# A change to a kernel

A Trainium2 kernel in Tile. Each change is traced through the code before it is run; then its result is given, and at the end why.

## The inputs

The reference program's inputs, by name, type and shape:

~~~text
L0_attn_x: float32 [2, 2048, 256]
L0_attn_Wq: float32 [256, 256]
L0_attn_Wk: float32 [256, 256]
L0_attn_Wv: float32 [256, 512]
L0_attn_Wg: float32 [256, 512]
L0_attn_Wgk1: float32 [256, 16]
L0_attn_Wgk2: float32 [16, 256]
L0_attn_bgk2: float32 [256]
L0_attn_Wo: float32 [512, 256]
L0_attn_g_norm_weight: float32 [128]
L0_ffn_Wr: float32 [256, 8]
L0_ffn_W1: float32 [8, 256, 384]
L0_ffn_W2: float32 [8, 384, 256]
L0_ffn_W3: float32 [8, 256, 384]
L1_attn_ln_gamma: float32 [256]
L1_attn_ln_beta: float32 [256]
L1_attn_W_in: float32 [256, 1024]
L1_attn_conv_w: float32 [512, 1, 4]
L1_attn_conv_b: float32 [512]
L1_attn_A_log: float32 [16]
L1_attn_B_mat: float32 [16, 512]
L1_attn_C_mat: float32 [512, 16]
L1_attn_D_vec: float32 [512]
L1_attn_Wd: float32 [512, 512]
L1_attn_bd: float32 [512]
L1_attn_W_out: float32 [512, 256]
L1_ffn_Wq: float32 [2048, 256]
L1_ffn_keys: float32 [8, 128, 2, 128]
L1_ffn_W_in: float32 [512, 256]
L1_ffn_W_out: float32 [256, 512]
L1_ffn_in_a: float32 [4096, 256]
L1_ffn_in_b: float32 [4096, 512]
L1_ffn_out_a: float32 [4096, 512]
L1_ffn_out_b: float32 [4096, 256]
L2_attn_W_ret: float32 [256, 256]
L2_attn_b_ret: float32 [256]
L2_attn_ln1_scale: float32 [256]
L2_attn_ln1_bias: float32 [256]
L2_attn_W1: float32 [256, 1024]
L2_attn_b1: float32 [1024]
L2_attn_W2: float32 [1024, 256]
L2_attn_b2: float32 [256]
L2_attn_ln2_scale: float32 [256]
L2_attn_ln2_bias: float32 [256]
L2_ffn_k0: bool [512, 1024]
L2_ffn_k1: bool [1024, 1024]
L2_ffn_k2: bool [1024, 256]
L2_ffn_s0: float32 []
L2_ffn_s1: float32 []
L2_ffn_s2: float32 []
L3_attn_q_proj_weight: float32 [256, 256]
L3_attn_k_proj_weight: float32 [256, 256]
L3_attn_v_proj_weight: float32 [256, 256]
L3_attn_o_proj_weight: float32 [256, 256]
L3_ffn_theta: float32 [256, 256]
L3_ffn_phi: float32 [256, 256]
L3_ffn_theta_noise: float32 [256, 256]
L3_ffn_phi_noise: float32 [256, 256]
~~~

## The kernel

This version passes the check below. Parts that the changes do not touch are left out, as marked.

~~~python
from contextlib import ExitStack
import concourse.bass as bass
import concourse.tile as tile
from concourse import mybir
from concourse._compat import with_exitstack
F32 = mybir.dt.float32
U32 = mybir.dt.uint32
U8 = mybir.dt.uint8
BF16 = mybir.dt.bfloat16
AF = mybir.ActivationFunctionType
ALU = mybir.AluOpType
AX = mybir.AxisListType
P = 128
B, S, D = 2, 2048, 256
T = B * S
NT = T // P
EPS = 1e-5
LEVELS = (64, 32, 16, 8, 4, 2, 1)
# ... lines 19 to 24 stand in the diff
                  ("b_ret", 2), ("b1", 8)):
    PP[_name] = _at
    _at += _n
NPP = _at
ROW = {}
_at = 0
for _name, _n in (("gnw", 128), ("ln1s", 256), ("ln1b", 256), ("b2", 256), ("ln2s", 256),
                  ("ln2b", 256), ("s", 3)):
# ... lines 33 to 40 stand in the diff
    n = len(pairs)
    for i, (lhsT, rhs) in enumerate(pairs):
        nc.tensor.matmul(out, lhsT, rhs, start=(i == 0), stop=(i == n - 1))
def norm(g, pool, src, dst, nt):
    nc = g.nc
    st = pool.tile([P, nt, 6], F32, name="ln_st", tag="ln_st")
    mv = pool.tile([P, nt, 2], F32, name="ln_mv", tag="ln_mv")
    for i in range(nt):
        nc.vector.bn_stats(st[:, i, :], src[:, i, :])
        nc.vector.bn_aggr(mv[:, i, :], st[:, i, :])
    rs = pool.tile([P, nt], F32, name="ln_rs", tag="ln_rs")
    nc.scalar.activation(rs, mv[:, :, 1], AF.Sqrt, bias=g.eps)
    nc.vector.reciprocal(rs, rs)
    for i in range(nt):
        nc.vector.tensor_scalar(dst[:, i, :], src[:, i, :], mv[:, i, 0:1], rs[:, i : i + 1],
                                ALU.subtract, ALU.mult)
def turn(g, src, dst, nt, scale=None, bias=None):
    nc = g.nc
    for c in range(2):
        ps = g.psum()
        for i in range(nt):
            nc.tensor.transpose(ps[:, i * P : (i + 1) * P], src[:, i, c * P : (c + 1) * P], g.ident)
        if scale is not None:
            nc.vector.tensor_scalar(dst[:, c, :], ps[:, : nt * P], scale[:, c : c + 1],
                                    bias[:, c : c + 1], ALU.mult, ALU.add)
        elif c == 0:
            nc.scalar.copy(dst[:, c, :], ps[:, : nt * P])
        else:
            nc.vector.tensor_copy(dst[:, c, :], ps[:, : nt * P])
def wload(g, name, cols, src):
# ... lines 71 to 322 stand in the diff
    nt = TB // P
    with ExitStack() as es:
        wp = es.enter_context(tc.tile_pool(name="l1a", bufs=1))
        wk = es.enter_context(tc.tile_pool(name="l1b", bufs=1))
        bt = wp.tile([P, 4, 16], F32, name="bt")
        nc.sync.dma_start(bt, a["l1_bt"])
        ct = wp.tile([16, 512], F32, name="ct")
        nc.sync.dma_start(ct, a["l1_ct"])
        na = wp.tile([16, 1], F32, name="na")
        nc.sync.dma_start(na, a["l1_alog"])
        nc.scalar.activation(na, na, AF.Exp)
        nc.vector.tensor_scalar(na, na, -1.0, None, ALU.mult)
        inv = wp.tile([P, 16], F32, name="inv")
        nc.vector.memset(inv, 1.0 / 512)
        wi = wload(g, "l1_wi", 2048, a["l1_wi"]).rearrange("p (k n) -> p k n", k=2)
        wd = wload(g, "l1_wd", 2048, a["l1_wd"]).rearrange("p (k n) -> p k n", k=4)
        wc = wload(g, "l1_wc", 2048, a["l1_wc"])
        wout = wc[:, 0:1024].rearrange("p (k n) -> p k n", k=4)
        fwi = wc[:, 1024:2048].rearrange("p (k n) -> p k n", k=2)
        wq = [wload(g, f"l1_wq{p}", 2048, a["l1_wq"][p]).rearrange("p (k n) -> p k n", k=2) for p in range(2)]
        keys = wload(g, "l1_keys", 2048, a["l1_keys"]).rearrange("p (m n) -> p m n", m=16)
        fwo = wload(g, "l1_fwo", 1024, a["l1_fwo"])[:, :1024].rearrange("p (k n) -> p k n", k=4)
# ... lines 345 to 347 left out
        for b in range(B):
            prev_xr = prev_hs = None
            for blk in range(S // TB):
                tok = b * S + blk * TB
                ti = tok // P
                xb = g.x[:, ti : ti + nt, :]
                xt = g.xT[:, :, tok : tok + TB]
                xn = wk.tile([P, nt, D], F32, name="xn1", tag="xn1", bufs=2)
# ... lines 356 to 379 left out
                xs = wk.tile([P, 4, TB], F32, name="xs", tag="xs")
# ... lines 381 to 389 left out
                la = wk.tile([P, 4, TB], F32, name="la1", tag="la1")
                for m2 in range(2):
                    ps = g.psum()
                    for i in range(2):
# ... lines 394 to 396 left out
                        nc.scalar.activation(la[:, m, :], ps[:, i * TB : (i + 1) * TB], AF.Abs,
                                             bias=pcol("bd", m))
# ... lines 399 to 407 left out
                pd = g.psum()
# ... lines 409 to 425 left out
                        nc.vector.scalar_tensor_tensor(xs[:, m, :], xs[:, m, :], pcol("D", m),
                                                       ps[:, i * TB : (i + 1) * TB], ALU.mult, ALU.add)
# ... lines 428 to 436 left out
def layer1_ffn(g, a, wk, xn, xt, xb, wq, keys, fwi, fwo, nt, TB):
# ... lines 438 to 441 left out
        ps = g.psum()
# ... lines 443 to 448 left out
        ps = g.psum()
# ... lines 450 to 464 left out
    for j in range(nt):
# ... lines 466 to 471 left out
        for h in range(8):
            G = wk.tile([P, 768], F32, name="G1", tag="G1", bufs=5)
# ... lines 474 to 479 left out
        ps = g.psum()
# ... lines 481 to 488 left out
        for h in range(8):
            G = wk.tile([P, 768], F32, name="G1", tag="G1", bufs=5)
# ... lines 491 to 495 left out
def layer2_attn(g, tc, a):
    nc = g.nc
    TB = 512
    nt = 4
    def row(name):
# ... lines 501 to 503 left out
    with ExitStack() as es:
        wk = es.enter_context(tc.tile_pool(name="l2a", bufs=1))
        wr = wload(g, "l2_wr", 512, a["l2_wr"])[:, :512].rearrange("p (k n) -> p k n", k=2)
        w1 = wload(g, "l2_w1", 2048, a["l2_w1"]).rearrange("p (k n) -> p k n", k=2)
        w2 = wload(g, "l2_w2", 2048, a["l2_w2"]).rearrange("p (k n) -> p k n", k=8)
# ... lines 509 to 565 left out
    TB = 512
    with ExitStack() as es:
        wk = es.enter_context(tc.tile_pool(name="l2b", bufs=1))
# ... lines 569 to 581 left out
        w1 = [wsl[k // 2][:, (k % 2) * 1024 : (k % 2 + 1) * 1024] for k in range(8)]
        w2 = wsl[4].rearrange("p (k n) -> p k n", k=8)
# ... lines 584 to 615 left out
    th = pool.tile([P, 4, 512], F32, name="th")
# ... lines 617 to 631 left out
def layer3_ffn(g, tc, a):
    nc = g.nc
    with ExitStack() as es:
        wk = es.enter_context(tc.tile_pool(name="l3f", bufs=2))
        cs = wk.tile([P, 2, 512], F32, name="cs", bufs=1)
        with tc.tile_pool(name="l3p", bufs=1) as pw:
# ... lines 638 to 653 left out
def layer3_attn(g, tc, a, out):
    nc = g.nc
    NQ = S // P
    with ExitStack() as es:
        wk = es.enter_context(tc.tile_pool(name="l3a", bufs=2))
# ... lines 659 to 662 left out
        wo = g.w3b[:, 1024:2048].rearrange("p (h n) -> p h n", h=4)
        sel = g.cst[:, CST["sel"] : CST["sel"] + P]
        one16 = g.cst[:, CST["one16"] : CST["one16"] + 1]
# ... lines 666 to 668 left out
        nc.vector.tensor_copy(mkb, g.cst[:, CST["maskq"] : CST["maskq"] + P])
# ... lines 670 to 686 left out
        def project(n8):
            G = Group()
# ... lines 689 to 693 left out
            def qk(n, w, k, st):
                def go():
                    dst = G.kT if w else G.qT
                    if k == 0:
                        st["ps"] = v_tile()
                    c = w * 512 + G.hg * P
                    nc.tensor.matmul(st["ps"], wqk[:, k, c : c + P],
                                     g.xT[:, k, G.b * S + n * 512 : G.b * S + (n + 1) * 512],
                                     start=(k == 0), stop=(k == 1))
                    if k == 1:
                        nc.scalar.activation(dst[:, n * 512 : (n + 1) * 512], st["ps"], AF.Identity,
                                             bias=one16 if w else 0.0)
# ... lines 706 to 710 left out
                        st["ps"] = v_tile()
# ... lines 712 to 728 left out
        def greatest(G, fill):
# ... lines 730 to 732 left out
            for qi in range(NQ):
                nk = (qi + 1) * P
                for ch in range((nk + 511) // 512):
# ... lines 736 to 738 left out
                    two = [s_tile(), s_tile()]
# ... lines 740 to 757 left out
        def fold(G, mp, n):
            mn = mns[n % 2]
            st = {}
            def one():
                nc.vector.tensor_reduce(mn.rearrange("p t (j e) -> p t j e", e=32)[:, :, :, 16],
                                        mp[:, 4 * n : 4 * n + 4], AX.X, ALU.min)
            def two():
                st["ps"] = v_tile()
                for i in range(4):
                    nc.tensor.transpose(st["ps"][:, i * P : (i + 1) * P], mn[:, i, :], g.ident)
            def three():
                qv = G.qT[:, n * 512 : (n + 1) * 512]
                nc.vector.tensor_tensor(qv, qv, st["ps"], ALU.add)
# ... lines 771 to 775 left out
        def divide(G, qb, av, out_pieces, direct):
# ... lines 777 to 780 left out
                st["ps"] = v_tile()
# ... lines 782 to 786 left out
            def prod(i2):
                def go():
                    ps = v_tile()
                    for i in range(2):
                        ii = 2 * i2 + i
# ... lines 792 to 804 left out
        def exponentials(G, late, direct):
# ... lines 806 to 810 left out
            for qb, kt, first, last in units:
                c0 = max(0, kt - 4 * qb) * P
                two = [s_tile(), s_tile()]
# ... lines 814 to 841 left out
        with tc.manual_schedule():
# ... lines 843 to 846 left out
            for n8 in range(8):
# ... lines 848 to 854 left out
                G = nxt
# ... lines 856 to 858 left out
def four_layers(ctx: ExitStack, tc: tile.TileContext, a, out):
    nc = tc.nc
    g = Ctx()
    g.nc = nc
    keep = ctx.enter_context(tc.tile_pool(name="keep", bufs=1))
    g.cst = keep.tile([P, NCST], F32, name="cst")
    nc.sync.dma_start(g.cst, a["cst"])
    g.ident = g.cst[:, 0:P]
    g.x = keep.tile([P, NT, D], F32, name="x")
    g.xT = keep.tile([P, 2, T], F32, name="xT")
    xin = a["x"].rearrange("b (n p) d -> p (b n) d", p=P)
    for n in range(8):
        nc.scalar.dma_start(g.x[:, 4 * n : 4 * n + 4, :], xin[:, 4 * n : 4 * n + 4, :])
    g.rows = keep.tile([P, NROW], F32, name="rows")
    nc.scalar.dma_start(g.rows, a["rows"].to_broadcast([P, NROW]))
    g.pp = keep.tile([P, NPP], F32, name="pp")
    nc.scalar.dma_start(g.pp, a["pp"])
    g.eps = keep.tile([P, 1], F32, name="eps")
# ... lines 877 to 887 stand in the diff
        w3 = ctx.enter_context(tc.tile_pool(name="w3", bufs=1))
        g.w3a = w3.tile([P, 2048], F32, name="w3a")
        nc.sync.dma_start(g.w3a, a["l3_wqk"])
        g.w3b = w3.tile([P, 2048], F32, name="w3b")
        nc.sync.dma_start(g.w3b, a["l3_wvo"])
        layer3_ffn(g, tc, a)
    layer3_attn(g, tc, a, out.rearrange("b (n p) d -> p (b n) d", p=P))
def _layout(v):
    import numpy as np
    def km(w):
        k, n = w.shape
        return np.ascontiguousarray(w.reshape(k // P, P, n).transpose(1, 0, 2).reshape(P, -1))
    def cat(*ws):
        return np.concatenate(ws, axis=1)
    def pc(x):
        return x.reshape(-1, P).T
    def heads(w):
        o = np.zeros((w.shape[0], 16, 32), w.dtype)
        o[:, :, :16] = w.reshape(w.shape[0], 16, 16)
        return o.reshape(w.shape[0], 512)
    f = np.float32
    i = np.arange(P)
# ... lines 910 to 919 stand in the diff
        cst8[:, n * 64 : (n + 1) * 64] = (i[:, None] // (2 * m) == c[None, :] // m) & (i[:, None] % (2 * m) < m)
    cst8[:, 7 * 64 :] = np.eye(P, dtype=bool)
    d = {"x": v["L0_attn_x"], "cst": cst, "cst8": cst8}
    d["l0_wA"] = km(cat(v["L0_attn_Wq"], v["L0_attn_Wk"], v["L0_attn_Wv"]))
    d["l0_wB"] = cat(km(v["L0_attn_Wg"]), km(v["L0_attn_Wo"]))
# ... lines 925 to 932 stand in the diff
    d["l1_bt"] = km(v["L1_attn_B_mat"].T).reshape(P, 4, 16)
    d["l1_ct"] = v["L1_attn_C_mat"].T
    d["l1_alog"] = v["L1_attn_A_log"].reshape(16, 1)
    wq = v["L1_ffn_Wq"].T
    d["l1_wq"] = np.stack([km(wq[:, :1024]), km(wq[:, 1024:])])
    d["l1_keys"] = v["L1_ffn_keys"].transpose(3, 2, 0, 1).reshape(P, -1)
    d["l1_fwo"] = km(v["L1_ffn_W_out"].T)
    d["tab_in"] = cat(v["L1_ffn_in_a"], v["L1_ffn_in_b"])
    d["tab_out"] = cat(v["L1_ffn_out_a"], v["L1_ffn_out_b"])
    d["l2_wr"] = km(v["L2_attn_W_ret"])
    d["l2_w1"] = km(v["L2_attn_W1"])
    d["l2_w2"] = km(v["L2_attn_W2"])
    k0, k1, k2 = (v[f"L2_ffn_k{n}"] for n in range(3))
    d["l2_k0"] = np.stack([km(k0[:256]), km(k0[256:])], axis=1)
    d["l2_k12"] = np.stack([km(k1[256 * q : 256 * (q + 1)]) for q in range(4)] + [km(k2)])
    d["l3_wqk"] = km(cat(heads(v["L3_attn_q_proj_weight"].T), heads(v["L3_attn_k_proj_weight"].T)))
    d["l3_wvo"] = cat(km(heads(v["L3_attn_v_proj_weight"].T)), km(heads(v["L3_attn_o_proj_weight"]).T))
    d["l3_th"] = np.stack([km(v["L3_ffn_" + n]) for n in ("theta", "theta_noise", "phi", "phi_noise")], axis=1)
    d["pp"] = cat(pc(v["L1_attn_ln_gamma"]), pc(v["L1_attn_ln_beta"]),
# ... lines 952 to 954 left out
    d["rows"] = np.concatenate(
        [v["L0_attn_g_norm_weight"], v["L2_attn_ln1_scale"], v["L2_attn_ln1_bias"], v["L2_attn_b2"],
         v["L2_attn_ln2_scale"], v["L2_attn_ln2_bias"]]
        + [np.reshape(v[f"L2_ffn_s{n}"], (1,)) for n in range(3)])[None]
# ... lines 959 to 975 left out
~~~

## The check

Each version is built for the chip and then run in the instruction-level simulator with its race detector on. The run must end, and the outputs must be finite and agree with the reference within bounds. A version can fail by a data race, a semaphore race, a deadlock, NaN or inf, wrong values, a read of memory that it has not written, or a refusal by the build. The simulator fills memory that was never written with NaN and refuses most reads of bytes that still belong to an earlier tile. Tile gives a tile its slot at its first write; tiles of one tag take their slots in the order in which the code first writes them, while other ready work may be reordered; a deadlock over slots is found when the kernel is built.

## Change 1, to the kernel above

~~~diff
--- before.py
+++ after.py
@@ -19,6 +19,9 @@
 NEG = -1e30
 TINY = 2.0 ** -116
 SLOT = 2048
+TB0 = 256
+MB = 256
+NBLK = 2 * T // MB + 7
 PP = {}
 _at = 0
 for _name, _n in (("gamma", 2), ("beta", 2), ("conv_w", 16), ("conv_b", 4), ("D", 4), ("bd", 4),
@@ -33,8 +36,9 @@
     ROW[_name] = _at
     _at += _n
 NROW = _at
-CST = {"ident": 0, "maskq": 128, "maskk": 256, "sel": 384, "one16": 512, "iota8": 513}
-NCST = 521
+CST = {"ident": 0, "maskq": 128, "tri": 256, "sel": 384, "one16": 512, "iota8": 513, "iotab": 521,
+       "iotap": 560}
+NCST = 561
 class Ctx:
     pass
 def mm(nc, out, pairs):
@@ -71,252 +75,340 @@
     t = g.w.tile([P, SLOT], F32, name=name, tag="w")
     g.nc.sync.dma_start(t[:, :cols], src)
     return t
-def layer0_attn(g, tc, a):
-    nc = g.nc
-    TB = 256
-    nch = TB // P
+def layer0(g, tc, a):
+    nc = g.nc
+    xgd = tc.dram_tile([NBLK * MB, D], F32, name="xgd")
+    yd = tc.dram_tile([NBLK * MB, D], F32, name="yd")
     with ExitStack() as es:
-        wp = es.enter_context(tc.tile_pool(name="gla1", bufs=1))
-        wk = es.enter_context(tc.tile_pool(name="gla2", bufs=2))
-        wA = wload(g, "l0_wA", 2048, a["l0_wA"]).rearrange("p (k n) -> p k n", k=2)
-        wB = wload(g, "l0_wB", 2048, a["l0_wB"])
-        wg = wB[:, 0:1024].rearrange("p (k n) -> p k n", k=2)
-        wo = wB[:, 1024:2048].rearrange("p (h n) -> p h n", h=4)
-        gk1 = wp.tile([P, 2, 16], F32, name="gk1")
-        nc.sync.dma_start(gk1, a["l0_gk1"])
-        gk2 = wp.tile([17, 256], F32, name="gk2")
-        nc.sync.dma_start(gk2, a["l0_gk2"])
-        lm = wp.tile([P, 7 * 64 + P], U8, name="lm")
-        nc.sync.dma_start(lm, a["cst8"])
-        cm = wp.tile([P, 2 * TB], F32, name="cm")
-        nc.vector.memset(cm, 1.0)
-        nc.vector.memset(cm.rearrange("p (n m) -> p n m", m=P)[:, :, 0:1], 0.0)
-        gnw = g.rows[:, ROW["gnw"] : ROW["gnw"] + P]
-        ATs = []
-        for i in range(2):
-            t = wp.tile([P, 2, 2 * nch, P], F32, name=f"AT{i}")
-            nc.gpsimd.memset(t, 0.0)
-            ATs.append(t)
-        for b in range(B):
-            St = wk.tile([P, 2, P], F32, name="St", tag="St", bufs=4)
-            nc.vector.memset(St, 0.0)
-            for blk in range(S // TB):
-                tok = b * S + blk * TB
-                ti = tok // P
-                AT = ATs[blk % 2]
-                xt = g.xT[:, :, tok : tok + TB]
-                if blk % 2 == 0:
-                    first_norm(g, wk, ti)
-                qT = wk.tile([P, 2, TB], F32, name="qT", tag="qT")
-                kT = wk.tile([P, 2, TB], F32, name="kT", tag="kT")
-                for dst, off in ((qT, 0), (kT, 256)):
-                    ps = g.psum()
-                    for c in range(2):
-                        mm(nc, ps[:, c * TB : (c + 1) * TB],
-                           [(wA[:, k, off + c * P : off + (c + 1) * P], xt[:, k, :]) for k in range(2)])
-                    if off == 0:
-                        nc.scalar.activation(dst.rearrange("p c n -> p (c n)"), ps, AF.Copy, scale=0.125)
-                    else:
-                        nc.vector.tensor_copy(dst.rearrange("p c n -> p (c n)"), ps)
-                v = wp.tile([P, nch, 512], F32, name="v", tag="v", bufs=1)
-                sg = wp.tile([P, nch, 512], F32, name="sg", tag="sg", bufs=1)
-                for i in range(nch):
-                    ps = g.psum()
-                    mm(nc, ps, [(xt[:, k, i * P : (i + 1) * P], wA[:, k, 512:1024]) for k in range(2)])
-                    nc.vector.tensor_copy(v[:, i, :], ps)
-                    ps = g.psum()
-                    mm(nc, ps, [(xt[:, k, i * P : (i + 1) * P], wg[:, k, :]) for k in range(2)])
-                    nc.scalar.activation(sg[:, i, :], ps, AF.Silu)
-                sg3 = sg.rearrange("p i (h d) -> p (i h) d", d=P)
-                nc.gpsimd.tensor_tensor(sg3, sg3, gnw.unsqueeze(1).to_broadcast([P, 4 * nch, P]), ALU.mult)
-                ps = g.psum()
-                mm(nc, ps[0:16, 0:TB], [(gk1[:, k, :], xt[:, k, :]) for k in range(2)])
-                z1 = wk.tile([17, TB], F32, name="z1", tag="z1")
-                nc.gpsimd.memset(z1, 1.0)
-                nc.vector.tensor_copy(z1[0:16, :], ps[0:16, 0:TB])
-                pz = g.psum()
-                for c in range(2):
-                    mm(nc, pz[:, c * TB : (c + 1) * TB], [(gk2[:, c * P : (c + 1) * P], z1)])
-                la = wk.tile([P, 2 * TB], F32, name="la", tag="la", bufs=1)
-                nc.scalar.activation(la, pz, AF.Abs)
-                nc.scalar.activation(la, la, AF.Exp, scale=-1.0)
-                lr = wk.tile([P, 2 * TB], F32, name="lr", tag="E")
-                nc.vector.tensor_scalar(lr, la, 1.0, 1.0, ALU.add, ALU.subtract)
-                nc.gpsimd.tensor_tensor(lr, la, lr, ALU.subtract)
-                nc.scalar.activation(la, la, AF.Ln, bias=g.one)
-                nc.gpsimd.tensor_tensor(la, la, lr, ALU.add)
-                nc.vector.scalar_tensor_tensor(la, pz, 0.0, la, ALU.min, ALU.subtract)
-                G = wk.tile([P, 2 * TB], F32, name="G", tag="G")
-                nc.vector.tensor_tensor_scan(G, cm, la, 0.0, ALU.mult, ALU.add)
-                eG = wk.tile([P, 2, TB], F32, name="eG", tag="eG")
-                nc.scalar.activation(eG.rearrange("p c n -> p (c n)"), G, AF.Exp, scale=1.0 / 16)
-                qh = wk.tile([P, 2, TB], F32, name="qh", tag="qh")
-                nc.vector.tensor_tensor(qh, qT, eG, ALU.mult)
-                kh = wk.tile([P, 2, TB], F32, name="kh", tag="kh", bufs=1)
-                kh3 = kh.rearrange("p c (i m) -> p (c i) m", m=P)
-                G3 = G.rearrange("p (n m) -> p n m", m=P)
-                nc.vector.tensor_tensor(kh3, G3[:, :, P - 1 : P].to_broadcast([P, 2 * nch, P]), G3, ALU.subtract)
-                nc.scalar.activation(kh, kh, AF.Exp, scale=1.0 / 16)
-                nc.gpsimd.tensor_tensor(kh, kh, kT, ALU.mult)
-                ps = g.psum()
-                for c in range(2):
-                    for i in range(nch):
-                        n = c * nch + i
-                        nc.tensor.transpose(ps[:, n * P : (n + 1) * P], kh[:, c, i * P : (i + 1) * P], g.ident)
-                ks = wk.tile([P, 2, nch, P], F32, name="ks", tag="ks", bufs=1)
-                nc.scalar.copy(ks.rearrange("p c i d -> p (c i d)"), ps)
-                pd = g.psum()
-                for c in range(2):
-                    for i in range(nch):
-                        n = c * nch + i
-                        for r in range(2):
-                            nc.tensor.matmul(pd[r * 64 : (r + 1) * 64, n * P : (n + 1) * P],
-                                             ks[:, c, i, r * 64 : (r + 1) * 64],
-                                             v[:, i, (2 * c + r) * P : (2 * c + r + 1) * P],
-                                             start=True, stop=True)
-                states = [St]
-                for i in range(nch):
-                    Sn = wk.tile([P, 2, P], F32, name="St", tag="St", bufs=4)
-                    for c in range(2):
-                        n = c * nch + i
-                        nc.vector.scalar_tensor_tensor(
-                            Sn[:, c, :], St[:, c, :], eG[:, c, (i + 1) * P - 1 : (i + 1) * P],
-                            pd[:, n * P : (n + 1) * P], ALU.mult, ALU.add)
-                    St = Sn
-                    states.append(Sn)
-                for li, m in enumerate(LEVELS):
-                    nb = 2 * TB // (2 * m)
-                    Gv = G.rearrange("p (n t m) -> p n t m", t=2, m=m)
-                    ref = Gv[:, :, 0, m - 1 : m].to_broadcast([P, nb, m])
-                    E = wk.tile([P, 2 * TB], F32, name="E", tag="E")
-                    Ev = E.rearrange("p (n t m) -> p n t m", t=2, m=m)
-                    nc.vector.tensor_tensor(Ev[:, :, 0, :], ref, Gv[:, :, 0, :], ALU.subtract)
-                    nc.vector.tensor_tensor(Ev[:, :, 1, :], Gv[:, :, 1, :], ref, ALU.subtract)
-                    nc.scalar.activation(E, E, AF.Exp, scale=1.0 / 16)
-                    qt = wk.tile([P, TB], F32, name="qt", tag="qt")
-                    qv = qT.rearrange("p c n -> p (c n)").rearrange("p (n t m) -> p n t m", t=2, m=m)
-                    nc.vector.tensor_tensor(qt.rearrange("p (n m) -> p n m", m=m), qv[:, :, 1, :],
-                                            Ev[:, :, 1, :], ALU.mult)
-                    nc.gpsimd.tensor_tensor(E, E, kT.rearrange("p c n -> p (c n)"), ALU.mult)
-                    for r in range(2):
-                        ps = g.psum()
-                        for n in range(2 * nch):
-                            nc.tensor.matmul(ps[:, n * 64 : (n + 1) * 64],
-                                             E[r * 64 : (r + 1) * 64, n * P : (n + 1) * P],
-                                             qt[r * 64 : (r + 1) * 64, n * 64 : (n + 1) * 64],
-                                             start=True, stop=True)
-                        nc.vector.copy_predicated(
-                            AT[:, r].rearrange("p e (n t m) -> p e n t m", t=2, m=m)[:, :, :, 1, :],
-                            lm[:, li * 64 : (li + 1) * 64].unsqueeze(1).to_broadcast([P, 2 * nch, 64])
-                            .rearrange("p e (n m) -> p e n m", m=m),
-                            ps[:, : 2 * nch * 64].rearrange("p (e n m) -> p e n m", e=2 * nch, m=m))
-                for r in range(2):
-                    ps = g.psum()
-                    for c in range(2):
-                        for i in range(nch):
-                            n = c * nch + i
-                            nc.tensor.matmul(ps[:, n * P : (n + 1) * P],
-                                             kT[r * 64 : (r + 1) * 64, c, i * P : (i + 1) * P],
-                                             qT[r * 64 : (r + 1) * 64, c, i * P : (i + 1) * P],
-                                             start=True, stop=True)
-                    nc.vector.copy_predicated(
-                        AT[:, r], lm[:, 7 * 64 :].unsqueeze(1).to_broadcast([P, 2 * nch, P]),
-                        ps.rearrange("p (e m) -> p e m", m=P))
-                o = wk.tile([P, nch, 4, P], F32, name="o", tag="o", bufs=1)
-                for i in range(nch):
-                    for r in range(2):
-                        ps = g.psum()
-                        for c in range(2):
-                            h = 2 * c + r
-                            nc.tensor.matmul(ps[:, c * P : (c + 1) * P], AT[:, r, c * nch + i, :],
-                                             v[:, i, h * P : (h + 1) * P], start=True, stop=False)
-                            nc.tensor.matmul(ps[:, c * P : (c + 1) * P],
-                                             qh[r * 64 : (r + 1) * 64, c, i * P : (i + 1) * P],
-                                             states[i][r * 64 : (r + 1) * 64, c, :], start=False, stop=True)
-                        nc.scalar.copy(o[:, i].rearrange("p (c r) d -> p c r d", r=2)[:, :, r, :],
-                                       ps[:, : 2 * P].rearrange("p (c d) -> p c d", c=2))
-                o3 = o.rearrange("p i h d -> p (i h) d")
-                sq = wk.tile([P, 4 * nch, P], F32, name="sq", tag="sq", bufs=1)
-                nc.gpsimd.tensor_tensor(sq, o3, o3, ALU.mult)
-                rr = wk.tile([P, 4 * nch], F32, name="rr", tag="rr")
-                nc.vector.tensor_reduce(rr, sq, AX.X, ALU.add)
-                nc.scalar.activation(rr, rr, AF.Sqrt, bias=g.eps, scale=1.0 / P)
-                nc.vector.reciprocal(rr, rr)
-                nc.vector.tensor_tensor(o3, o3, rr.unsqueeze(2).to_broadcast([P, 4 * nch, P]), ALU.mult)
-                nc.gpsimd.tensor_tensor(o3, o3, sg3, ALU.mult)
-                py = g.psum()
-                for i in range(nch):
-                    ps = g.psum()
-                    for h in range(4):
-                        nc.tensor.transpose(ps[:, h * P : (h + 1) * P], o[:, i, h, :], g.ident)
-                    oT = wk.tile([P, 4, P], F32, name="oT", tag="oT")
-                    nc.scalar.copy(oT.rearrange("p h t -> p (h t)"), ps)
-                    mm(nc, py[:, i * D : (i + 1) * D], [(oT[:, h, :], wo[:, h, :]) for h in range(4)])
-                xs = g.x[:, ti : ti + nch, :].rearrange("p i d -> p (i d)")
-                nc.vector.tensor_tensor(xs, xs, py, ALU.add)
-def first_norm(g, pool, ti):
-    xn = pool.tile([P, 4, D], F32, name="xn0", tag="xn0", bufs=1)
-    norm(g, pool, g.x[:, ti : ti + 4, :], xn, 4)
-    turn(g, xn, g.xT[:, :, ti * P : (ti + 4) * P], 4)
-def layer0_moe(g, tc, a):
-    nc = g.nc
-    TB = 512
-    NB = T // TB
-    with ExitStack() as es:
-        wp = es.enter_context(tc.tile_pool(name="moe1", bufs=1))
-        wk = es.enter_context(tc.tile_pool(name="moe2", bufs=2))
-        wr = wp.tile([P, 2, 8], F32, name="wr")
+        pg = es.enter_context(tc.tile_pool(name="pg", bufs=5, space=bass.MemoryType.PSUM))
+        pe = es.enter_context(tc.tile_pool(name="pe", bufs=3, space=bass.MemoryType.PSUM))
+        g.psum = lambda: pg.tile([P, 512], F32, name="ps_g", tag="m")
+        g.psum2 = lambda: pe.tile([P, 512], F32, name="ps_e", tag="m")
+        rt = es.enter_context(tc.tile_pool(name="route", bufs=1, side="right"))
+        r = route(g, tc, a, rt, xgd)
+        with ExitStack() as es2:
+            att = Attn0(g, es2, tc, a)
+            mo = es.enter_context(tc.tile_pool(name="moe", bufs=2, side="right", reuse_waits="tile"))
+            done = 0
+            for n in range(S // TB0):
+                for b in range(B):
+                    att.block(b, n)
+                    step = 2 * n + b + 1
+                    while done < (step - 2) * NBLK / 14:
+                        expert_block(g, a, mo, r, done, xgd, yd)
+                        done += 1
+        yw = es.enter_context(tc.tile_pool(name="mix", bufs=6, reuse_waits="tile"))
+        for t in range(NT):
+            for j in range(2):
+                y = yw.tile([P, D], F32, name="yg", tag="yg")
+                nc.gpsimd.indirect_dma_start(y, None, yd, bass.IndirectOffsetOnAxis(ap=r.pos[:, j, t : t + 1], axis=0))
+                nc.vector.scalar_tensor_tensor(g.x[:, t, :], y, r.wt[j][:, t : t + 1], g.x[:, t, :],
+                                               ALU.mult, ALU.add)
+def route(g, tc, a, rt, xgd):
+    nc = g.nc
+    r = Ctx()
+    r.pos = rt.tile([P, 2, NT], U32, name="pos")
+    r.wi = rt.tile([P, NBLK], U32, name="wi")
+    r.wt = [rt.tile([P, NT], F32, name=f"wt{j}") for j in range(2)]
+    cst = g.cst
+    with tc.tile_pool(name="route2", bufs=1, side="right") as wk:
+        wr = wk.tile([P, 2, 8], F32, name="wr")
         nc.sync.dma_start(wr, a["l0_wr"])
-        top = wp.tile([P, NT, 8], F32, name="top")
-        idx = wp.tile([P, NT, 8], U32, name="idx")
-        for n in range(NB):
-            ps = g.psum()
+        xn = wk.tile([P, NT, D], F32, name="xn0")
+        top = wk.tile([P, NT, 8], F32, name="top")
+        idx = wk.tile([P, NT, 8], U32, name="idx")
+        for n in range(NT // 4):
+            t4 = slice(4 * n, 4 * n + 4)
+            norm(g, wk, g.x[:, t4, :], xn[:, t4, :], 4)
+            turn(g, xn[:, t4, :], g.xT[:, :, n * 512 : (n + 1) * 512], 4)
+            ps = g.psum2()
             for i in range(4):
                 mm(nc, ps[:, i * 8 : (i + 1) * 8],
                    [(g.xT[:, k, (4 * n + i) * P : (4 * n + i + 1) * P], wr[:, k, :]) for k in range(2)])
             for i in range(4):
                 nc.vector.max(top[:, 4 * n + i, :], ps[:, i * 8 : (i + 1) * 8])
                 nc.vector.max_index(idx[:, 4 * n + i, :], top[:, 4 * n + i, :], ps[:, i * 8 : (i + 1) * 8])
-        e = wp.tile([P, NT], F32, name="e")
+        e = r.wt[1]
         nc.vector.tensor_tensor(e, top[:, :, 1], top[:, :, 0], ALU.subtract)
         nc.scalar.activation(e, e, AF.Exp)
-        w1 = wp.tile([P, NT], F32, name="w1")
-        nc.vector.tensor_scalar(w1, e, 1.0, None, ALU.add)
-        nc.vector.reciprocal(w1, w1)
-        nc.vector.tensor_tensor(e, e, w1, ALU.mult)
-        fi = wp.tile([P, NT, 2], F32, name="fi")
-        nc.vector.tensor_copy(fi, idx[:, :, 0:2])
-        iota = g.cst[:, CST["iota8"] : CST["iota8"] + 8].unsqueeze(1).to_broadcast([P, NT, 8])
-        comb = wp.tile([P, NT, 8], F32, name="comb")
-        c2 = wp.tile([P, NT, 8], F32, name="c2")
-        for t, j, wt in ((comb, 0, w1), (c2, 1, e)):
-            nc.vector.tensor_tensor(t, iota, fi[:, :, j : j + 1].to_broadcast([P, NT, 8]), ALU.is_equal)
-            nc.vector.tensor_tensor(t, t, wt.unsqueeze(2).to_broadcast([P, NT, 8]), ALU.mult)
-        nc.vector.tensor_tensor(comb, comb, c2, ALU.add)
-        for ex in range(8):
-            w13 = wload(g, f"w13_{ex}", 1536, a["l0_w13"][ex])[:, :1536].rearrange("p (k n) -> p k n", k=2)
-            w2 = wload(g, f"w2_{ex}", 768, a["l0_w2"][ex])[:, :768].rearrange("p (k n) -> p k n", k=3)
-            for n in range(NB):
-                xt = g.xT[:, :, n * TB : (n + 1) * TB]
-                act = wk.tile([P, 3, TB], F32, name="act", tag="act")
-                for c in range(3):
-                    ph = g.psum()
-                    mm(nc, ph, [(w13[:, k, c * P : (c + 1) * P], xt[:, k, :]) for k in range(2)])
-                    pg = g.psum()
-                    mm(nc, pg, [(w13[:, k, 384 + c * P : 384 + (c + 1) * P], xt[:, k, :]) for k in range(2)])
-                    nc.scalar.activation(act[:, c, :], ph, AF.Silu)
-                    nc.vector.tensor_tensor(act[:, c, :], act[:, c, :], pg, ALU.mult)
-                for i2 in range(2):
-                    py = g.psum()
-                    for i in range(2):
-                        ii = 2 * i2 + i
-                        mm(nc, py[:, i * D : (i + 1) * D],
-                           [(act[:, c, ii * P : (ii + 1) * P], w2[:, c, :]) for c in range(3)])
-                    for i in range(2):
-                        ii = 4 * n + 2 * i2 + i
-                        nc.vector.scalar_tensor_tensor(g.x[:, ii, :], py[:, i * D : (i + 1) * D],
-                                                       comb[:, ii, ex : ex + 1], g.x[:, ii, :],
-                                                       ALU.mult, ALU.add)
+        nc.vector.tensor_scalar(r.wt[0], e, 1.0, None, ALU.add)
+        nc.vector.reciprocal(r.wt[0], r.wt[0])
+        nc.vector.tensor_tensor(e, e, r.wt[0], ALU.mult)
+        fi = wk.tile([P, 2, NT], F32, name="fi")
+        nc.vector.tensor_copy(fi, idx[:, :, 0:2].rearrange("p t j -> p j t"))
+        iota = cst[:, CST["iota8"] : CST["iota8"] + 8].unsqueeze(2).to_broadcast([P, 8, NT])
+        oh = [wk.tile([P, 8, NT], F32, name=f"oh{j}") for j in range(3)]
+        for j in range(2):
+            nc.vector.tensor_tensor(oh[j], iota, fi[:, j : j + 1, :].to_broadcast([P, 8, NT]), ALU.is_equal)
+        nc.vector.tensor_tensor(oh[2], oh[0], oh[1], ALU.add)
+        one = wk.tile([P, P], F32, name="ones")
+        nc.gpsimd.memset(one, 1.0)
+        ps = g.psum2()
+        o2 = oh[2].rearrange("p e t -> p (e t)")
+        nc.tensor.matmul(ps[:, 0:256], cst[:, CST["tri"] : CST["tri"] + P], o2, start=True, stop=True)
+        nc.tensor.matmul(ps[:, 256:512], one, o2, start=True, stop=True)
+        keepon = wk.tile([P, 8, NT], F32, name="keepon")
+        nc.gpsimd.memset(keepon, 1.0)
+        nc.gpsimd.memset(keepon[:, :, 0:1], 0.0)
+        inc = wk.tile([P, 8, NT], F32, name="inc")
+        nc.vector.tensor_tensor_scan(inc.rearrange("p e t -> p (e t)"), keepon.rearrange("p e t -> p (e t)"),
+                                     ps[:, 256:512], 0.0, ALU.mult, ALU.add)
+        nb = wk.tile([P, 8], F32, name="nb")
+        nc.vector.tensor_scalar(nb, inc[:, :, NT - 1], 1.0 / MB, 0.5 - 0.5 / MB, ALU.mult, ALU.add)
+        nc.vector.tensor_scalar(nb, nb, 8388608.0, None, ALU.add)
+        nc.vector.tensor_scalar(nb, nb, 8388608.0, None, ALU.subtract)
+        end = wk.tile([P, 8], F32, name="end")
+        nc.vector.tensor_tensor_scan(end, one[:, 0:8], nb, 0.0, ALU.mult, ALU.add)
+        nc.vector.tensor_tensor(nb, end, nb, ALU.subtract)
+        incf = inc.rearrange("p e t -> p (e t)")
+        nc.vector.tensor_tensor(incf, incf, ps[:, 256:512], ALU.subtract)
+        nc.vector.tensor_tensor(incf, incf, ps[:, 0:256], ALU.add)
+        nc.vector.scalar_tensor_tensor(inc, nb.unsqueeze(2).to_broadcast([P, 8, NT]), float(MB), inc,
+                                       ALU.mult, ALU.add)
+        pf = wk.tile([P, 2, NT], F32, name="pf")
+        for j in range(2):
+            nc.vector.tensor_tensor(oh[j], oh[j], inc, ALU.mult)
+            nc.vector.tensor_reduce(pf[:, j, :], oh[j].rearrange("p e t -> p t e"), AX.X, ALU.add)
+        nc.vector.tensor_copy(r.pos, pf)
+        for t in range(NT):
+            for j in range(2):
+                ins = nc.gpsimd.indirect_dma_start(xgd, bass.IndirectOffsetOnAxis(ap=r.pos[:, j, t : t + 1], axis=0),
+                                                   xn[:, t, :], None)
+                if t or j:
+                    tc.declare_no_dep(ins.ins, group="deal", reason="no two tokens share a row")
+                tc.add_to_no_dep_group("deal", ins.ins)
+        cmp = wk.tile([P, NBLK, 8], F32, name="cmp")
+        blk = cst[:, CST["iotab"] : CST["iotab"] + NBLK]
+        nc.vector.tensor_tensor(cmp, end.unsqueeze(1).to_broadcast([P, NBLK, 8]),
+                                blk.unsqueeze(2).to_broadcast([P, NBLK, 8]), ALU.is_le)
+        be = wk.tile([P, NBLK], F32, name="be")
+        nc.vector.tensor_reduce(be, cmp, AX.X, ALU.add)
+        nc.vector.tensor_scalar(be, be, 7.0, float(P), ALU.min, ALU.mult)
+        nc.vector.tensor_scalar(r.wi, be, cst[:, CST["iotap"] : CST["iotap"] + 1], None, ALU.add)
+    return r
+def expert_block(g, a, mo, r, n, xgd, yd):
+    nc = g.nc
+    W = mo.tile([P, 2304], F32, name="we", tag="we")
+    nc.gpsimd.indirect_dma_start(W, None, a["l0_w"], bass.IndirectOffsetOnAxis(ap=r.wi[:, n : n + 1], axis=0))
+    w13 = W[:, 0:1536].rearrange("p (k n) -> p k n", k=2)
+    w2 = W[:, 1536:2304].rearrange("p (k n) -> p k n", k=3)
+    xg = mo.tile([P, 2, D], F32, name="xg", tag="xg")
+    rows = slice(n * MB, (n + 1) * MB)
+    nc.sync.dma_start(xg, xgd[rows, :].rearrange("(i p) d -> p i d", p=P))
+    xt = mo.tile([P, 2, MB], F32, name="xgT", tag="xgT")
+    ps = g.psum2()
+    for k in range(2):
+        for i in range(2):
+            nc.tensor.transpose(ps[:, (2 * k + i) * P : (2 * k + i + 1) * P], xg[:, i, k * P : (k + 1) * P], g.ident)
+    nc.scalar.copy(xt.rearrange("p k n -> p (k n)"), ps)
+    act = mo.tile([P, 3, MB], F32, name="act", tag="act")
+    for c in range(3):
+        ps = g.psum2()
+        h, u = ps[:, 0:MB], ps[:, MB : 2 * MB]
+        mm(nc, h, [(w13[:, k, c * P : (c + 1) * P], xt[:, k, :]) for k in range(2)])
+        mm(nc, u, [(w13[:, k, 384 + c * P : 384 + (c + 1) * P], xt[:, k, :]) for k in range(2)])
+        th = mo.tile([P, MB], F32, name="th", tag="th")
+        nc.scalar.activation(th, h, AF.Tanh, scale=0.5)
+        nc.vector.scalar_tensor_tensor(th, th, 1.0, h, ALU.add, ALU.mult)
+        nc.vector.scalar_tensor_tensor(act[:, c, :], th, 0.5, u, ALU.mult, ALU.mult)
+    ps = g.psum2()
+    for i in range(2):
+        mm(nc, ps[:, i * D : (i + 1) * D], [(act[:, c, i * P : (i + 1) * P], w2[:, c, :]) for c in range(3)])
+    y = mo.tile([P, 2, D], F32, name="ye", tag="ye")
+    nc.scalar.copy(y.rearrange("p i d -> p (i d)"), ps)
+    nc.sync.dma_start(yd[rows, :].rearrange("(i p) d -> p i d", p=P), y)
+class Attn0:
+    def __init__(self, g, es, tc, a):
+        nc = g.nc
+        self.g, self.nch = g, TB0 // P
+        wp = self.wp = es.enter_context(tc.tile_pool(name="gla1", bufs=1))
+        self.wk = es.enter_context(tc.tile_pool(name="gla2", bufs=2))
+        wA = wp.tile([P, 2048], F32, name="l0_wA")
+        nc.sync.dma_start(wA, a["l0_wA"])
+        self.wA = wA.rearrange("p (k n) -> p k n", k=2)
+        wB = wp.tile([P, 2048], F32, name="l0_wB")
+        nc.sync.dma_start(wB, a["l0_wB"])
+        self.wg = wB[:, 0:1024].rearrange("p (k n) -> p k n", k=2)
+        self.wo = wB[:, 1024:2048].rearrange("p (h n) -> p h n", h=4)
+        self.gk1 = wp.tile([P, 2, 16], F32, name="gk1")
+        nc.sync.dma_start(self.gk1, a["l0_gk1"])
+        self.gk2 = wp.tile([17, 256], F32, name="gk2")
+        nc.sync.dma_start(self.gk2, a["l0_gk2"])
+        self.lm = wp.tile([P, 7 * 64 + P], U8, name="lm")
+        nc.sync.dma_start(self.lm, a["cst8"])
+        self.cm = wp.tile([P, 2 * TB0], F32, name="cm")
+        nc.vector.memset(self.cm, 1.0)
+        nc.vector.memset(self.cm.rearrange("p (n m) -> p n m", m=P)[:, :, 0:1], 0.0)
+        self.ATs = []
+        for i in range(2):
+            t = wp.tile([P, 2, 2 * self.nch, P], F32, name=f"AT{i}")
+            nc.gpsimd.memset(t, 0.0)
+            self.ATs.append(t)
+        self.St = [None, None]
+    def block(self, b, blk):
+        g, nch, wk, wA, wg, wo, lm, TB = self.g, self.nch, self.wk, self.wA, self.wg, self.wo, self.lm, TB0
+        nc = g.nc
+        gnw = g.rows[:, ROW["gnw"] : ROW["gnw"] + P]
+        if blk == 0:
+            self.St[b] = wk.tile([P, 2, P], F32, name="St", tag="St", bufs=5)
+            nc.gpsimd.memset(self.St[b], 0.0)
+        St = self.St[b]
+        tok = b * S + blk * TB
+        ti = tok // P
+        AT = self.ATs[b]
+        xt = g.xT[:, :, tok : tok + TB]
+        qT = wk.tile([P, 2, TB], F32, name="qT", tag="qT")
+        kT = wk.tile([P, 2, TB], F32, name="kT", tag="kT")
+        for dst, off in ((qT, 0), (kT, 256)):
+            ps = g.psum()
+            for c in range(2):
+                mm(nc, ps[:, c * TB : (c + 1) * TB],
+                   [(wA[:, k, off + c * P : off + (c + 1) * P], xt[:, k, :]) for k in range(2)])
+            nc.scalar.activation(dst.rearrange("p c n -> p (c n)"), ps, AF.Copy, scale=1.0 if off else 0.125)
+        v = wk.tile([P, nch, 512], F32, name="v", tag="v")
+        sg = wk.tile([P, nch, 512], F32, name="sg", tag="sg")
+        for i in range(nch):
+            ps = g.psum()
+            mm(nc, ps, [(xt[:, k, i * P : (i + 1) * P], wA[:, k, 512:1024]) for k in range(2)])
+            nc.scalar.copy(v[:, i, :], ps)
+            ps = g.psum()
+            mm(nc, ps, [(xt[:, k, i * P : (i + 1) * P], wg[:, k, :]) for k in range(2)])
+            nc.scalar.activation(sg[:, i, :], ps, AF.Tanh, scale=0.5)
+            nc.vector.scalar_tensor_tensor(sg[:, i, :], sg[:, i, :], 1.0, ps, ALU.add, ALU.mult)
+        sg3 = sg.rearrange("p i (h d) -> p (i h) d", d=P)
+        nc.gpsimd.tensor_tensor(sg3, sg3, gnw.unsqueeze(1).to_broadcast([P, 4 * nch, P]), ALU.mult)
+        ps = g.psum()
+        mm(nc, ps[0:16, 0:TB], [(self.gk1[:, k, :], xt[:, k, :]) for k in range(2)])
+        z1 = wk.tile([17, TB], F32, name="z1", tag="z1")
+        nc.gpsimd.memset(z1, 1.0)
+        nc.vector.tensor_copy(z1[0:16, :], ps[0:16, 0:TB])
+        pz = g.psum()
+        for c in range(2):
+            mm(nc, pz[:, c * TB : (c + 1) * TB], [(self.gk2[:, c * P : (c + 1) * P], z1)])
+        la = wk.tile([P, 2 * TB], F32, name="la", tag="la", bufs=1)
+        nc.scalar.activation(la, pz, AF.Abs)
+        nc.scalar.activation(la, la, AF.Exp, scale=-1.0)
+        lr = wk.tile([P, 2 * TB], F32, name="lr", tag="E")
+        nc.vector.tensor_scalar(lr, la, 1.0, 1.0, ALU.add, ALU.subtract)
+        nc.gpsimd.tensor_tensor(lr, la, lr, ALU.subtract)
+        nc.scalar.activation(la, la, AF.Ln, bias=g.one)
+        nc.gpsimd.tensor_tensor(la, la, lr, ALU.add)
+        nc.vector.scalar_tensor_tensor(la, pz, 0.0, la, ALU.min, ALU.subtract)
+        G = wk.tile([P, 2 * TB], F32, name="G", tag="G")
+        nc.vector.tensor_tensor_scan(G, self.cm, la, 0.0, ALU.mult, ALU.add)
+        eG = wk.tile([P, 2, TB], F32, name="eG", tag="eG")
+        nc.scalar.activation(eG.rearrange("p c n -> p (c n)"), G, AF.Exp, scale=1.0 / 16)
+        qh = wk.tile([P, 2, TB], F32, name="qh", tag="qh")
+        nc.vector.tensor_tensor(qh, qT, eG, ALU.mult)
+        kh = wk.tile([P, 2, TB], F32, name="kh", tag="kh", bufs=1)
+        kh3 = kh.rearrange("p c (i m) -> p (c i) m", m=P)
+        G3 = G.rearrange("p (n m) -> p n m", m=P)
+        nc.vector.tensor_tensor(kh3, G3[:, :, P - 1 : P].to_broadcast([P, 2 * nch, P]), G3, ALU.subtract)
+        nc.scalar.activation(kh, kh, AF.Exp, scale=1.0 / 16)
+        nc.gpsimd.tensor_tensor(kh, kh, kT, ALU.mult)
+        ps = g.psum()
+        for c in range(2):
+            for i in range(nch):
+                n = c * nch + i
+                nc.tensor.transpose(ps[:, n * P : (n + 1) * P], kh[:, c, i * P : (i + 1) * P], g.ident)
+        ks = wk.tile([P, 2, nch, P], F32, name="ks", tag="ks", bufs=1)
+        nc.scalar.copy(ks.rearrange("p c i d -> p (c i d)"), ps)
+        pd = g.psum()
+        for c in range(2):
+            for i in range(nch):
+                n = c * nch + i
+                for r in range(2):
+                    nc.tensor.matmul(pd[r * 64 : (r + 1) * 64, n * P : (n + 1) * P],
+                                     ks[:, c, i, r * 64 : (r + 1) * 64],
+                                     v[:, i, (2 * c + r) * P : (2 * c + r + 1) * P],
+                                     start=True, stop=True)
+        states = [St]
+        for i in range(nch):
+            Sn = wk.tile([P, 2, P], F32, name="St", tag="St", bufs=5)
+            for c in range(2):
+                n = c * nch + i
+                nc.vector.scalar_tensor_tensor(
+                    Sn[:, c, :], St[:, c, :], eG[:, c, (i + 1) * P - 1 : (i + 1) * P],
+                    pd[:, n * P : (n + 1) * P], ALU.mult, ALU.add)
+            St = Sn
+            states.append(Sn)
+        self.St[b] = St
+        for li, m in enumerate(LEVELS):
+            nb = 2 * TB // (2 * m)
+            Gv = G.rearrange("p (n t m) -> p n t m", t=2, m=m)
+            ref = Gv[:, :, 0, m - 1 : m].to_broadcast([P, nb, m])
+            E = wk.tile([P, 2 * TB], F32, name="E", tag="E")
+            Ev = E.rearrange("p (n t m) -> p n t m", t=2, m=m)
+            nc.vector.tensor_tensor(Ev[:, :, 0, :], ref, Gv[:, :, 0, :], ALU.subtract)
+            nc.vector.tensor_tensor(Ev[:, :, 1, :], Gv[:, :, 1, :], ref, ALU.subtract)
+            nc.scalar.activation(E, E, AF.Exp, scale=1.0 / 16)
+            qt = wk.tile([P, TB], F32, name="qt", tag="qt")
+            qv = qT.rearrange("p c n -> p (c n)").rearrange("p (n t m) -> p n t m", t=2, m=m)
+            nc.vector.tensor_tensor(qt.rearrange("p (n m) -> p n m", m=m), qv[:, :, 1, :],
+                                    Ev[:, :, 1, :], ALU.mult)
+            nc.gpsimd.tensor_tensor(E, E, kT.rearrange("p c n -> p (c n)"), ALU.mult)
+            two = [g.psum(), g.psum()]
+            for n in range(2 * nch):
+                for r in range(2):
+                    nc.tensor.matmul(two[r][:, n * 64 : (n + 1) * 64],
+                                     E[r * 64 : (r + 1) * 64, n * P : (n + 1) * P],
+                                     qt[r * 64 : (r + 1) * 64, n * 64 : (n + 1) * 64],
+                                     start=True, stop=True)
+            for r in range(2):
+                nc.vector.copy_predicated(
+                    AT[:, r].rearrange("p e (n t m) -> p e n t m", t=2, m=m)[:, :, :, 1, :],
+                    lm[:, li * 64 : (li + 1) * 64].unsqueeze(1).to_broadcast([P, 2 * nch, 64])
+                    .rearrange("p e (n m) -> p e n m", m=m),
+                    two[r][:, : 2 * nch * 64].rearrange("p (e n m) -> p e n m", e=2 * nch, m=m))
+        two = [g.psum(), g.psum()]
+        for c in range(2):
+            for i in range(nch):
+                n = c * nch + i
+                for r in range(2):
+                    nc.tensor.matmul(two[r][:, n * P : (n + 1) * P],
+                                     kT[r * 64 : (r + 1) * 64, c, i * P : (i + 1) * P],
+                                     qT[r * 64 : (r + 1) * 64, c, i * P : (i + 1) * P],
+                                     start=True, stop=True)
+        for r in range(2):
+            nc.vector.copy_predicated(
+                AT[:, r], lm[:, 7 * 64 :].unsqueeze(1).to_broadcast([P, 2 * nch, P]),
+                two[r].rearrange("p (e m) -> p e m", m=P))
+        o = wk.tile([P, nch, 4, P], F32, name="o", tag="o", bufs=1)
+        two = [g.psum(), g.psum()]
+        for i in range(nch):
+            for c in range(2):
+                for r in range(2):
+                    h = 2 * c + r
+                    n = 2 * i + c
+                    nc.tensor.matmul(two[r][:, n * P : (n + 1) * P], AT[:, r, c * nch + i, :],
+                                     v[:, i, h * P : (h + 1) * P], start=True, stop=False)
+                for r in range(2):
+                    n = 2 * i + c
+                    nc.tensor.matmul(two[r][:, n * P : (n + 1) * P],
+                                     qh[r * 64 : (r + 1) * 64, c, i * P : (i + 1) * P],
+                                     states[i][r * 64 : (r + 1) * 64, c, :], start=False, stop=True)
+        for r in range(2):
+            nc.scalar.copy(o.rearrange("p i (c r) d -> p (i c) r d", r=2)[:, :, r, :],
+                           two[r].rearrange("p (n d) -> p n d", d=P))
+        o3 = o.rearrange("p i h d -> p (i h) d")
+        sq = wk.tile([P, 4 * nch, P], F32, name="sq", tag="sq", bufs=1)
+        nc.gpsimd.tensor_tensor(sq, o3, o3, ALU.mult)
+        rr = wk.tile([P, 4 * nch], F32, name="rr", tag="rr")
+        nc.vector.tensor_reduce(rr, sq, AX.X, ALU.add)
+        nc.scalar.activation(rr, rr, AF.Sqrt, bias=g.eps4, scale=4.0 / P)
+        nc.vector.reciprocal(rr, rr)
+        nc.vector.tensor_tensor(o3, o3, rr.unsqueeze(2).to_broadcast([P, 4 * nch, P]), ALU.mult)
+        nc.gpsimd.tensor_tensor(o3, o3, sg3, ALU.mult)
+        py = g.psum()
+        for i in range(nch):
+            ps = g.psum()
+            for h in range(4):
+                nc.tensor.transpose(ps[:, h * P : (h + 1) * P], o[:, i, h, :], g.ident)
+            oT = wk.tile([P, 4, P], F32, name="oT", tag="oT")
+            nc.scalar.copy(oT.rearrange("p h t -> p (h t)"), ps)
+            mm(nc, py[:, i * D : (i + 1) * D], [(oT[:, h, :], wo[:, h, :]) for h in range(4)])
+        xs = g.x[:, ti : ti + nch, :].rearrange("p i d -> p (i d)")
+        nc.vector.tensor_tensor(xs, xs, py, ALU.add)
 def layer1(g, tc, a):
     nc = g.nc
     TB = 256
@@ -877,11 +969,12 @@
     nc.vector.memset(g.eps, EPS)
     g.one = keep.tile([P, 1], F32, name="one")
     nc.vector.memset(g.one, 1.0)
+    g.eps4 = keep.tile([P, 1], F32, name="eps4")
+    nc.vector.memset(g.eps4, 4 * EPS)
+    layer0(g, tc, a)
     with tc.tile_pool(name="pm", bufs=8, space=bass.MemoryType.PSUM) as pm:
         g.psum = lambda: pm.tile([P, 512], F32, name="ps_m", tag="m")
         with tc.tile_pool(name="w", bufs=7) as g.w:
-            layer0_attn(g, tc, a)
-            layer0_moe(g, tc, a)
             layer1(g, tc, a)
             layer2_attn(g, tc, a)
             layer2_ffn(g, tc, a)
@@ -910,10 +1003,12 @@
     cst = np.zeros((P, NCST), f)
     cst[:, 0:128] = np.eye(P, dtype=f)
     cst[:, 128:256] = np.where(i[None, :] > i[:, None], f(NEG), f(0))
-    cst[:, 256:384] = np.where(i[:, None] > i[None, :], f(NEG), f(0))
+    cst[:, 256:384] = i[:, None] < i[None, :]
     cst[:, 384:512] = i[:, None] == 32 * (i[None, :] // 32) + 16
     cst[:, 512] = i % 32 == 16
     cst[:, 513:521] = np.arange(8)
+    cst[:, 521:560] = np.arange(39)
+    cst[:, 560] = i
     cst8 = np.zeros((P, 7 * 64 + P), bool)
     for n, m in enumerate(LEVELS):
         c = np.arange(64)
@@ -925,8 +1020,8 @@
     d["l0_gk1"] = km(v["L0_attn_Wgk1"]).reshape(P, 2, 16)
     d["l0_gk2"] = np.concatenate([v["L0_attn_Wgk2"], v["L0_attn_bgk2"][None]], axis=0)
     d["l0_wr"] = km(v["L0_ffn_Wr"]).reshape(P, 2, 8)
-    d["l0_w13"] = np.stack([km(cat(v["L0_ffn_W1"][e], v["L0_ffn_W3"][e])) for e in range(8)])
-    d["l0_w2"] = np.stack([km(v["L0_ffn_W2"][e]) for e in range(8)])
+    d["l0_w"] = np.concatenate([cat(km(cat(v["L0_ffn_W1"][e], v["L0_ffn_W3"][e])), km(v["L0_ffn_W2"][e]))
+                                for e in range(8)], axis=0)
     d["l1_wi"] = km(v["L1_attn_W_in"])
     d["l1_wd"] = km(v["L1_attn_Wd"])
     d["l1_wc"] = cat(km(v["L1_attn_W_out"]), km(v["L1_ffn_W_in"].T))
~~~

### Trace

1. The diff, hunk by hunk.
- Constants: `TB0 = 256`, `MB = 256`, `NBLK = 2 * T // MB + 7`.
- `CST`: `maskk` becomes `tri`; `iotab` and `iotap` are added; `NCST` is 561.
- `layer0` replaces `layer0_attn` and `layer0_moe`. It adds DRAM tiles `xgd` and `yd`, PSUM pools `pg` (5) and `pe` (3), and SBUF pools `route`, `route2`, `moe`, `mix`.
- `route`: norms, top two, row numbers, scatter into `xgd`, block-to-expert table `r.wi`.
- `expert_block`: gathers weights, reads 256 rows of `xgd`, writes 256 rows of `yd`.
- `Attn0`: the attention body, with Silu written through Tanh, `St` with 5 slots, and banks in pairs.
- `four_layers`: adds `g.eps4` and calls `layer0` before pool `pm`.
- `_layout`: fills `tri`, `iotab`, `iotap`; `l0_w` joins two weight arrays.

2. Constants. T = 4096, so NBLK = 8192/256 + 7 = 39. `iotab` spans columns 521 to 559, 39 of them, filled by `np.arange(39)`. `iotap` is column 560. Index and width agree. Whether an omitted line of layer 3 still names `maskk` cannot be seen; the printed copy there uses `maskq`.

3. Does SBUF hold the pools? Each tile is rounded up to 32 bytes per partition.
- keep: 2272 + 32768 + 32768 + 5664 + 192 + 96 = 73760.
- route: 256 + 160 + 256 = 672.
- gla1: 16384 + 128 + 1024 + 576 + 2048 + 8192 = 28352.
- gla2: St 5120; qT, kT, E, G, eG, qh, oT at 4096 each, 28672; v and sg 16384; z1 2048; la 2048; kh 2048; ks 2048; qt 2048; o and sq 8192; rr 64. Sum 68672.
- moe: 18432 + 4096 + 4096 + 6144 + 2048 + 4096 = 38912.
- Total 210368. The Trainium skill's SBUF page leaves about 208 KiB, 212992 bytes, after the descriptor scratch. It fits by about 2,500 bytes. `route2` (about 42 KiB) closes before gla and moe open.

4. PSUM. 5 + 3 = 8 tiles of one bank each, and `pm` opens only after `layer0` has closed its stack. In `block`, the largest set held at once is a pair `two`, or `py` with one `ps`; five slots cover either. An expert uses one tile at a time out of three. No slot cycle follows.

5. Do the paired matmuls break accumulation? For a given n, `two[0]` gets start=True from AT, then `two[1]` does, then each is closed by its half-row matmul. The two groups are in different banks, and the group for n closes before n+1 starts in the same bank. The PSUM page's bank-wide clearing therefore hits only finished groups. The 64-row matmuls for r = 0 and r = 1 also go to separate banks, as these two row tiles must with no wait or explicit drain between them.

6. Operand legality. `th` with `h`, then `th` with `u`, each have one PSUM tensor. `incf` with `ps` also has one. `z1`, `sg3` and the Pool products are all in SBUF. All PSUM writes are fp32 from TensorE.

7. Gate arithmetic. `(tanh(z/2) + 1) * z` equals 2·silu(z). The norm uses scale 4/P and bias 4·EPS, so `rr` is half of the old factor, and the product is unchanged. In the expert the factor 0.5 is explicit. Both agree with the old values.

8. Row numbers. `tri[k, m] = k < m`, so the first matmul counts earlier partitions. The second gives column totals. `keepon` restarts the scan at t = 0 of each expert, and subtracting the totals makes it exclusive. `nb`: a count of 0 gives 0.498, rounded to 0; 256 gives 1.498, rounded to 1; 257 gives 1.502, rounded to 2. Adding 2^23 rounds to an integer in fp32. `end - nb` is the first block of the expert. Positions are distinct and at most 9983.

9. Block table. `be` counts ends at or below the block number and is capped at 7, so unused tail blocks use expert 7. `wi = 128*be + p` indexes `l0_w`, whose rows number 8·128 and whose width is 1536 + 768 = 2304. In bounds.

10. Loop trips. At n = 0, b = 0 or 1, step is 1 or 2 and the bound is at most 0: no expert. Step 3 has bound 2.79, so blocks 0 to 2 run. The middle trip, step 9, has bound 19.5, so `done` reaches 20. The last step, 16, has bound 39.0, so blocks 0 to 38 all run. All of `yd` is written before the mix.

11. The scatters carry `declare_no_dep` in group "deal". Their rows are disjoint by step 8, so their mutual order is free. `expert_block` is not declared in that group. Whether its read of `xgd` waits on every member rests with the builder; nothing printed removes that edge.

12. Who writes the rows that `expert_block` reads? The only writers of `xgd` are `nc.gpsimd.indirect_dma_start(xgd, ..., xn[:, t, :], None)`, 32·2 DMAs of 128 rows, 8192 rows. `xgd` has 39·256 = 9984 rows. The load `nc.sync.dma_start(xg, xgd[rows, :]...)` runs for n = 0 to 38 and covers all of them. At least 1792 rows are never written, whatever the routing. No memset or zeroing DMA of `xgd` is in the diff.

13. Could the unwritten rows be harmless? With true transposition they stay in their own columns: h, u and y of a padding token touch only its own row of `yd`, and the mix gathers only positions in `r.pos`. Final outputs could therefore be finite. If the transpose is evaluated as a product with the identity, NaN·0 spreads NaN to the chunk's real tokens. Either way the load itself reads never-written DRAM, which the simulator fills with NaN, and `xg`, `xt`, `th` and `yd` carry it. A check at the read or on intermediates stops there. Padding starts at the tail of expert 0's last block unless its count is a multiple of 256.

14. Buffers after the loop. `moe` stays open while `mix` takes 6 KiB on the left, after gla closed. The update of `g.x` by attention precedes the mix by data dependence on `g.x`. No fault.

15. Weighing. Space, banks, values and indices close. The one certain fault is in step 12: 1792 or more rows of `xgd` are read unwritten, on every schedule. It is forecast to appear as a read of memory never written, with NaN on the way as its other face. The doubt is that padding results are never gathered, so a check of outputs alone could let it through.

Verdict before the run: it reads memory that it has not written, or goes out of bounds (chance of passing: 30 in 100).

### Result

The version produced NaN or inf.

~~~text
NonfiniteError: xgd_82 has 64768 nan elements, 98.828125%
~~~

## Trying a fix

Step 12 found this fault: the message's 64768 NaN elements, 98.828125% of one 256 by 256 block, are 253 unwritten rows of `xgd`. A repair must fill every row before any scatter; `yd` needs nothing, since all 39 blocks write it.

~~~diff
--- before.py
+++ after.py
@@ -139,4 +139,7 @@
         iota = cst[:, CST["iota8"] : CST["iota8"] + 8].unsqueeze(2).to_broadcast([P, 8, NT])
         oh = [wk.tile([P, 8, NT], F32, name=f"oh{j}") for j in range(3)]
+        nc.gpsimd.memset(oh[2], 0.0)
+        nc.sync.dma_start(xgd[:, :].rearrange("(n p) d -> p n d", p=P),
+                          oh[2].rearrange("p e t -> p (e t)").unsqueeze(1).to_broadcast([P, NBLK * MB // P, D]))
         for j in range(2):
             nc.vector.tensor_tensor(oh[j], iota, fi[:, j : j + 1, :].to_broadcast([P, 8, NT]), ALU.is_equal)
~~~

One DMA puts zeros into all 9984 rows. Its source `oh[2]` is overwritten only after it completes, and `r.pos` descends from that sum, so every scatter follows the zeros even if group "deal" drops edges. No space is added. Open risks are the broadcast SBUF source being refused, and a second fault behind the first, such as the edge from the scatters to the blocks' loads. Chance of passing: 66 in 100.

The patched version passed the check.

The run confirms that the build takes the broadcast source and that no NaN stops the run; the patched version was not run on a chip. The patch cures the fault: `xgd` is defined before the deal. It gives up one overlap: the add into `oh[2]`, and so the row counting, waits for the clearing DMA. A separate zero tile in `route2` would avoid that, but the order of the zeros before the scatters would then rest on the edges on `xgd`, and the run does not show whether group "deal" leaves those in place. The try asks too much of a repair: only the rows that no token takes need a fill, and a fill of those rows alone could come at any time before the blocks' loads.

## Why change 1 failed

The deciding rule, that unwritten memory is NaN, is the check's. Before the change `layer0_moe` ran each expert over all tokens straight from `g.xT`, so no padding existed.

Padding rows of `yd` are never gathered through `r.pos`. On a chip, stale finite bytes would be harmless. Stale NaN could reach real tokens if the transpose multiplies by `g.ident`; the Trainium skill's TensorE page gives `out = in.T @ identity`. Harm is therefore unsettled (not run).

The trace in hindsight. The cause was right, and step 12 decided it. Step 15 put a read of unwritten memory first and NaN second; the run reported the second. The sums, including 210368 bytes and 1792 rows, recount correctly. The result settles that the check stops on `xgd` itself, although padding results are not gathered. Step 13's NaN·0 question stays open. Step 11 says that the scatters carry `declare_no_dep`, but `if t or j:` leaves out the first one, which only joins the group. Step 11 left the edge from the scatters to the loads to the builder; the patched version passed with the race detector on. Step 2 rested on left-out lines. No second fault showed.

To carry over. When dense work is replaced by scattering tokens into padded blocks that are later loaded whole, count rows written against rows loaded, and look for the line that initialises the padding.
